# A change to a kernel

A Trainium2 kernel in raw Bass. Each change is traced through the code before it is run; then its result is given, and at the end why.

## The inputs

From the reference program:

~~~python
kernel_name = 'mk_xattn_seq_d4_seqx_r8_3c7c26'
~~~

The reference program's inputs, by name, type and shape:

~~~text
x: float32 [32, 100, 128]
ctx_1024: float32 [32, 1444, 128]
L0_xattn_attn_norm_w: float32 [128]
L0_xattn_to_qkv_w: float32 [128, 3072]
L0_xattn_to_out_w: float32 [1024, 128]
L0_xattn_persist_mem: float32 [16, 16, 64]
L0_xattn_mem_pool_norm_w: float32 [128]
L0_xattn_to_mem_tokens_w: float32 [128, 128]
L0_xattn_ff_norm_w: float32 [128]
L0_xattn_ff_w1: float32 [128, 682]
L0_xattn_ff_b1: float32 [682]
L0_xattn_ff_w2: float32 [341, 128]
L0_xattn_ff_b2: float32 [128]
L1_xattn_Wq: float32 [128, 128]
L1_xattn_bq: float32 [128]
L1_xattn_Wk: float32 [128, 128]
L1_xattn_bk: float32 [128]
L1_xattn_Wv: float32 [128, 128]
L1_xattn_bv: float32 [128]
L1_xattn_Wo: float32 [128, 128]
L1_xattn_bo: float32 [128]
L1_xattn_gamma: float32 [128]
L1_xattn_beta: float32 [128]
L2_xattn_Wq1: float32 [128, 128]
L2_xattn_Wkv1: float32 [128, 256]
L2_xattn_Wo1: float32 [128, 128]
L2_xattn_bo1: float32 [128]
L2_xattn_Wq2: float32 [128, 128]
L2_xattn_Wkv2: float32 [128, 256]
L2_xattn_Wo2: float32 [128, 128]
L2_xattn_bo2: float32 [128]
L2_xattn_Wff1: float32 [128, 1024]
L2_xattn_bff1: float32 [1024]
L2_xattn_Wff2: float32 [512, 128]
L2_xattn_bff2: float32 [128]
L2_xattn_ln1_s: float32 [128]
L2_xattn_ln1_b: float32 [128]
L2_xattn_ln2_s: float32 [128]
L2_xattn_ln2_b: float32 [128]
L2_xattn_ln3_s: float32 [128]
L2_xattn_ln3_b: float32 [128]
~~~

## The kernel

This version passes the check below. Parts that the changes do not touch are left out, as marked.

~~~python
from contextlib import ExitStack
import numpy as np
import concourse.bass as bass
from concourse import mybir
F32 = mybir.dt.float32
BF16 = mybir.dt.bfloat16
ALU = mybir.AluOpType
ACT = mybir.ActivationFunctionType
AX = mybir.AxisListType
B, T, S, D = 32, 100, 1444, 128
H = 16
P = 128
# ... lines 13 to 18 left out
KEYS0 = T + 1 + NPM
E0 = H * DH0
DFF0 = int(D * 4 * 2 / 3)
FF0_TILES = 3
FF0 = -(-DFF0 // FF0_TILES)
FF2_TILES = 4
# ... lines 25 to 32 left out
STREAMS = ["local", "prep1", "cross1", "cross2", "final"]
LIGHT = {
    "bank_l": [
        ("xn", 1, "dve", "local"), ("pool_ms", 1, "dve", "local"), ("mem", 1, "dve", "local"), ("qk", PAIRS, "dve", "local"),
        ("val0", 2, "act", "local"), ("score0", 4, "dve", "local"), ("probT0", 4, "act", "local"), ("oT0", 2, "act", "local"),
        ("out0", 1, "dve", "local"), ("fx0", 1, "dve", "local"), ("ffa", 1, "dve", "local"), ("ffg", 1, "dve", "local"),
        ("ffo", 1, "dve", "local")],
# ... lines 40 to 44 left out
    "bank_s": [
        ("x1T", 1, "act", "prep1"), ("q1", 1, "dve", "prep1"), ("h3T", 1, "dve", "final"), ("lin", 1, "dve", "final"),
        ("gate", 1, "dve", "final"), ("ff2o", 1, "dve", "final"), ("x3T", 1, "act", "final"), ("sc3", 3, "act", "final"),
        ("pT3", 3, "act", "final"), ("out3", 1, "dve", "final"), ("v2", 3, "act", "cross2"), ("k1", 3, "act", "prep1"),
        ("v1", 3, "act", "prep1"), ("max2T", 1, "dve", "cross2"), ("max1T", 1, "dve", "prep1"), ("pv2T", 1, "dve", "cross2"),
        ("o2T", 1, "act", "cross2"), ("out2", 1, "dve", "cross2")],
}
BANK_OF = {name: b for b, table in LIGHT.items() for name, _, _, _ in table}
STREAM_OF = {name: stream for table in LIGHT.values() for name, _, _, stream in table}
READER = {name: reader for table in LIGHT.values() for name, _, reader, _ in table}
NORMS = {"local": ["xs0", "xs_ff"], "cross1": ["xs_l1", "xs_ln1", "xs_ln2"], "final": ["xs_ln3"]}
K_CUTS = [(0, 482), (482, 481), (963, 481)]
TILES = -(-H * T // P)
MSTEPS = TILES * len(K_CUTS)
GROUP = 4
USTEPS = H // GROUP * NC
# ... lines 61 to 79 stand in the diff
            return ctx.enter_context(nc.sbuf_tensor(name, shape, dt))
        sems = {}
        loaded = ctx.enter_context(nc.semaphore("weights_loaded"))
        preset = ctx.enter_context(nc.semaphore("preset"))
# ... lines 84 to 87 left out
        mask0 = sb("mask0", [T, KEYS0])
# ... lines 89 to 95 left out
        w_ff1 = sb("w_ff1", [P, 2 * FF0_TILES * FF0])
        b_ff1 = sb("b_ff1", [FF0, 2 * FF0_TILES])
        w_ff2 = sb("w_ff2", [FF0, FF0_TILES, D])
# ... lines 99 to 105 left out
        wf1 = sb("wf1", [P, 2 * FF2_TILES * D])
        bf1 = sb("bf1", [P, 2 * FF2_TILES])
        wf2 = sb("wf2", [P, FF2_TILES, D])
# ... lines 109 to 112 left out
        x0 = sb("x0", [T, D])
        ctx_buffers = [sb(f"ctxT{n}", [P, S]) for n in range(3)]
        ctxT = {"local": ctx_buffers[0], "cross1": ctx_buffers[0], "prep1": ctx_buffers[1], "final": ctx_buffers[2],
                "cross2": ctx_buffers[2]}
# ... lines 117 to 123 left out
        kbd0 = sb("kbd0", [P, PAIRS, 2, KEYS0])
        val0 = sb("val0", [KEYS0, E0])
        sm = sb("sm", [T, H, KEYS0])
        p3 = sm[:].rearrange("p h k -> p (h k)")[:, 0:S]
# ... lines 128 to 130 left out
        egate = sb("egate", [P, 4, T])
        hid = sb("hid", [P, 4, T])
        vs = sb("vs", [T, D])
        stat = {st: sb("stat_" + st, [P, 64]) for st in ("local", "cross1", "cross2", "final")}
        junk = {st: sb("junk_" + st, [T, D]) for st in ("local", "cross1", "cross2", "final")}
        xs = {st: sb("xs_" + st, [T, D]) for st in NORMS}
        hT = {st: sb("hT_" + st, [P, T]) for st in ("local", "prep1", "cross1", "final")}
        on = {st: sb("on_" + st, [T, D]) for st in ("cross1", "cross2")}
        oT = {st: sb("oT_" + st, [P, T]) for st in ("cross1", "cross2")}
        x1 = sb("x1", [T, D])
# ... lines 141 to 170 left out
        loads = [
# ... lines 172 to 174 left out
            (w_ff1[:], a["w_ff1"]), (b_ff1[:], a["b_ff1"]), (w_ff2[:], a["w_ff2"]), (w1[:], a["w1"]),
# ... lines 176 to 178 left out
            (val0[T + 1:KEYS0, :], a["pm_v"]),
        ]
        with nc.Block() as block:
            @block.sync
            def _(sp):
# ... lines 184 to 186 left out
                for j in range(2):
                    sp.dma_start(kbd0[64 * j:64 * j + 64, :, j, T + 1:KEYS0],
# ... lines 189 to 197 left out
            def _(pool_eng):
# ... lines 199 to 203 left out
        def iteration(batches):
            uses = {b: [(name, i) for name, n, _, stream in table if stream in batches for i in range(n)]
                    for b, table in LIGHT.items()}
            def sem(name):
                base = name.removesuffix("_out")
                if name in READER:
                    name = BANK_OF[name] + "_filled"
                elif base in READER:
                    name = BANK_OF[base] + "_read_" + READER[base]
                if name not in sems:
                    sems[name] = ctx.enter_context(nc.semaphore(name))
                return sems[name]
            def nth(name, n):
                base = name.removesuffix("_out")
                if base not in READER:
                    return sem(name), n
                order = uses[BANK_OF[base]]
                at = order.index((base, n - 1))
                if name in READER:
                    return sem(name), at + 1
                return sem(name), sum(READER[use] == READER[base] for use, _ in order[:at + 1])
# ... lines 225 to 232 left out
            def other(eng, stream, name, n):
                if stream in batches:
                    eng.wait_ge(*nth(name, n))
            def normed_at(name):
# ... lines 237 to 243 stand in the diff
                    def park_queries(L):
                        for n, part in enumerate(("hi", "mid", "lo")):
                            sp.wait_ge(*nth(f"q{L}_{part}", 1))
                            sp.dma_start(q_dram[L][n], qpart[part][:]).then_inc(sem(f"q{L}_parked"), 16)
                    def stack_queries(L):
                        if L == 1:
                            sp.wait_ge(*nth("q1_parked", 48))
                        for t, (_, qp) in enumerate(TERMS):
# ... lines 252 to 255 left out
                    def stack_keys(L, g):
                        for t, (kp, _) in enumerate(TERMS):
# ... lines 258 to 266 left out
                    def local():
                        b = batches["local"]
                        yield 0
                        sp.dma_start(x0[:], a["x"][b]).then_inc(sem("x0_in"), 16)
                        sp.dma_start(ctxT["local"][:], a["ctxT"][b]).then_inc(sem("ctxT_local_in"), 16)
                    def prep1():
                        b = batches["prep1"]
                        yield 0.2
                        sp.dma_start(ctxT["prep1"][:], a["ctxT"][b]).then_inc(sem("ctxT_prep1_in"), 16)
# ... lines 276 to 280 left out
                        for g in range(4):
                            yield 77.7 + 11.4 * g
                            for part in ("hi", "mid", "lo"):
                                sp.wait_ge(*nth(f"k1_{part}", 3))
                            other(sp, "cross2", "score2", NC * (g + 1))
# ... lines 286 to 292 stand in the diff
                            sp.wait_ge(*nth(f"k1_stacked{g}", STACKED))
                    def cross1():
                        b = batches["cross1"]
                        yield 14
                        other(sp, "local", "pool", 1)
# ... lines 298 to 304 stand in the diff
                        yield 7
                        stack_queries(2)
                        for g in range(4):
# ... lines 308 to 310 left out
                            if g == 1:
                                yield 30
                                other(sp, "final", "sc3", 3)
                                sp.dma_start(ctxT["cross2"][:], a["ctxT"][b]).then_inc(sem("ctxT_cross2_in"), 16)
                        yield 63
                        stack_maxima(2)
                    def final():
                        b = batches["final"]
                        yield 0.3
                        sp.dma_start(ctxT["final"][:], a["ctxT"][b]).then_inc(sem("ctxT_final_in"), 16)
                        sp.dma_start(ctxN[:, 0:NFULL, :], a["ctx_main"][b]).then_inc(sem("ctxN_in"), 16)
                        sp.dma_start(ctxN[0:TAIL, NFULL, :], a["ctx_tail"][b]).then_inc(sem("ctxN_in"), 16)
# ... lines 323 to 329 stand in the diff
                def _(pe):
                    mm = nc.tensor.matmul
                    def transpose(name, src, width, rows_, *ready):
# ... lines 333 to 340 left out
                    def key_piece(L, n, wk, stream):
                        pe.wait_ge(*nth(f"ctxT_{stream}_in", 16))
                        bank_free(pe, f"k{L}", n)
                        at, w = K_CUTS[n]
                        mm(bank(f"k{L}", n)[:, 0:w], wk, ctxT[stream][:, at:at + w], start=True, stop=True).then_inc(sem(f"k{L}"), 1)
                    def value_piece(L, n, wv, stream):
                        pe.wait_ge(*nth(f"ctxT_{stream}_in", 16))
                        bank_free(pe, f"v{L}", n)
                        for i in range(4):
                            at, w = CHUNKS[4 * n + i]
                            last = mm(bank(f"v{L}", n)[0:w, i * D:(i + 1) * D], ctxT[stream][:, at:at + w], wv, start=True, stop=True)
                        last.then_inc(sem(f"v{L}"), 1)
                    def row_scores(L, n):
# ... lines 354 to 357 left out
                        elif L == 1:
                            other(pe, "cross2", "max2_read", MSTEPS)
# ... lines 360 to 396 left out
                    def cross(L, tick):
                        for u in range(USTEPS + LAG):
                            yield tick + UTICK * u
# ... lines 400 to 403 left out
                    def pv_rows(L):
                        pe.wait_ge(*nth(f"pv{L}", 4))
                        bank_free(pe, f"pv{L}T")
                        for g in range(4):
                            last = nc.tensor.transpose(bank(f"pv{L}T")[0:T, g * P:(g + 1) * P], pv[:, g * T:(g + 1) * T], ident[:])
# ... lines 409 to 422 stand in the diff
                            bank_free(pe, "qk", p)
                            for n, (w, at) in enumerate(((w_qkv, 0), (w_qkv, E0), (w_rot, 0), (w_rot, E0))):
                                last = mm(bank("qk", p)[:, n * W:(n + 1) * W], w[:, at + p * P:at + (p + 1) * P], xnT[:],
# ... lines 426 to 437 stand in the diff
                                p = 2 * g + i
                                last = mm(bank("score0", g)[0:T, i * 2 * KEYS0:(i + 1) * 2 * KEYS0], qT0[:, p, :],
# ... lines 440 to 446 stand in the diff
                                last = nc.tensor.transpose(bank("probT0", g)[0:KEYS0, i * T:(i + 1) * T], sm[:, 4 * g + i, :],
                                                           ident[0:T, 0:T])
# ... lines 449 to 455 stand in the diff
                                h = 8 * n + i
                                j, k = h % 2, i // 2
# ... lines 458 to 480 stand in the diff
                            last = mm(bank("ffo")[0:T, 0:D], hid[0:FF0, t, :], w_ff2[:, t, :], start=(t == 0), stop=(t == FF0_TILES - 1))
                        last.then_inc(sem("ffo"), 1)
                    def prep1():
# ... lines 484 to 486 left out
                        project("q1", w1[:, 0, :], hT["prep1"][:], D, T, *nth("x1T_out", 1))
                        for n in range(3):
                            yield 45 + 2 * n
                            key_piece(1, n, w1[:, 1, :], "prep1")
                        for n in range(3):
                            yield 52 + 2 * n
                            value_piece(1, n, w1[:, 2, :], "prep1")
# ... lines 494 to 498 left out
                    def cross1():
                        yield from cross(1, 0.5)
# ... lines 501 to 523 left out
                        for g in range(4):
# ... lines 525 to 527 left out
                            for i in range(4):
                                last = nc.tensor.transpose(bank("probTs", g)[0:T, i * T:(i + 1) * T], sm[:, 4 * g + i, 0:T], ident[0:T, 0:T])
# ... lines 530 to 548 left out
                    def cross2():
# ... lines 550 to 563 left out
                    def final():
# ... lines 565 to 577 left out
                        for t in range(FF2_TILES):
                            last = mm(bank("ff2o")[0:T, 0:D], hid[:, t, :], wf2[:, t, :], start=(t == 0), stop=(t == FF2_TILES - 1))
# ... lines 580 to 582 left out
                        for n in range(3):
# ... lines 584 to 589 left out
                            mm(bank("sc3", n)[0:T, 0:w], hT["final"][:], ctxT["final"][:, at:at + w], start=True, stop=True
# ... lines 591 to 606 left out
                    run(local=local, prep1=prep1, cross1=cross1, cross2=cross2, final=final)
                @block.scalar
                def _(act):
# ... lines 610 to 614 left out
                    def key_piece(L, n):
# ... lines 616 to 619 left out
                        if n == 0:
                            if L == 2:
                                other(act, "cross2", "max2_read", MSTEPS)
                                for g in range(4):
                                    other(act, "cross2", f"k2_stacked{g}", STACKED)
                                other(act, "prep1", "k1_lo", 3)
# ... lines 626 to 640 left out
                    def cross(L, tick):
                        scale = float(np.float32(1) / np.sqrt(np.float32(DH))) if L == 1 else 0.125
                        for u in range(USTEPS):
                            yield tick + UTICK * u
# ... lines 645 to 647 left out
                                act.wait_ge(*nth(f"prob{L}_used", u - PROBS + 1))
                            elif L == 2 and u == 0:
                                other(act, "cross1", "prob1_used", USTEPS)
                            nc.scalar.activation(prob[u % PROBS][0:w, :], unit[0:w, u % 2, 0:GROUP * T], ACT.Exp, scale=scale
# ... lines 652 to 673 stand in the diff
                        yield 0.6
                        move("x1T", 0, hT["prep1"][:], bank("x1T")[:, 0:T])
                        for n in range(3):
# ... lines 677 to 681 left out
                    def cross1():
                        yield from cross(1, 0.7)
# ... lines 684 to 687 left out
                        for g in range(4):
                            yield 72 + 1.8 * g
                            act.wait_ge(*nth("scs_out", g + 1))
                            d = sm[:, 4 * g:4 * g + 4, 0:T]
                            nc.scalar.activation(d, d, ACT.Exp, scale=0.125).then_inc(sem("exps"), 1)
                        for g in range(4):
                            yield 78.2 + 1.5 * g
                            if g == 0:
                                other(act, "local", "oT0", 2)
# ... lines 697 to 702 left out
                    def cross2():
# ... lines 704 to 706 left out
                        yield from cross(2, 66.2)
                        yield 118
                        move("o2T", 0, oT["cross2"][:], bank("o2T")[:, 0:T])
                    def final():
                        yield 10.5
                        act.wait_ge(*nth("gate_out", 1))
                        nc.scalar.activation(egate[:], gate[:], ACT.Exp, scale=-GELU).then_inc(sem("eg2"), 1)
                        yield 19
                        move("x3T", 0, hT["final"][:], bank("x3T")[:, 0:T])
# ... lines 716 to 721 left out
                        nc.scalar.activation(p3, p3, ACT.Exp, bias=stat["final"][0:T, 52:53], accum_out=stat["final"][0:T, 53:54]
# ... lines 723 to 732 left out
                    run(local=local, prep1=prep1, cross1=cross1, cross2=cross2, final=final)
                @block.vector
                def _(dve):
                    v = nc.vector
                    steps = [0]
                    def link(ins):
                        steps[0] += 1
                        ins.then_inc(sem("dve_step"), 1)
                        dve.wait_ge(sem("dve_step"), steps[0])
                    def normed(name, src, tick, kind, *ready):
                        st = next(s for s in NORMS if name in NORMS[s])
                        sta = stat[st]
                        yield tick
                        if ready:
                            dve.wait_ge(*ready)
                        if kind == "rms":
                            link(v.tensor_tensor_reduce(junk[st][:], src, src, 1.0 / D, 0.0, ALU.mult, ALU.add, sta[0:T, 11:12]))
                        else:
                            link(v.bn_stats(sta[0:T, 4:10], src))
                            link(v.bn_aggr(sta[0:T, 10:12], sta[0:T, 4:10]))
                        v.tensor_scalar(sta[0:T, 1:2], sta[0:T, 11:12], EPS_RMS if kind == "rms" else EPS_LN, None, ALU.add
                                        ).then_inc(sem("norm_var_" + st), 1)
                        yield tick + 2
                        dve.wait_ge(*nth("norm_rstd_" + st, NORMS[st].index(name) + 1))
                        if kind == "rms":
                            v.tensor_scalar(xs[st][:], src, sta[0:T, 2:3], None, ALU.mult).then_inc(sem("xs_" + st), 1)
                        else:
                            v.tensor_scalar(xs[st][:], src, sta[0:T, 10:11], sta[0:T, 2:3], ALU.subtract, ALU.mult
                                            ).then_inc(sem("xs_" + st), 1)
# ... lines 762 to 771 left out
                    def sums(st, width, tag):
                        for g in range(4):
                            dve.wait_ge(*nth("exp" + tag, g + 1))
                            last = v.tensor_reduce(stat[st][0:T, 32 + 4 * g:36 + 4 * g], sm[:, 4 * g:4 * g + 4, 0:width], AX.X, ALU.add)
                        link(last)
                        v.reciprocal(stat[st][0:T, 32:48], stat[st][0:T, 32:48]).then_inc(sem("rsum" + tag), 1)
                    def add_out(name, dst, res, bias, tag):
                        st = STREAM_OF[name]
                        dve.wait_ge(*nth(name, 1))
                        v.tensor_tensor(junk[st][:], bank(name)[0:T, 0:D], bias, ALU.add).then_inc(sem(name + "_out"), 1)
                        dve.wait_ge(*nth(name + "_out", 1))
                        v.tensor_tensor(dst, junk[st][:], res, ALU.add).then_inc(sem(tag), 1)
                    def split_queries(L):
                        dve.wait_ge(*nth(f"q{L}", 1))
                        if L == 1:
                            v.tensor_scalar(qf[:], bank("q1")[:, 0:T], col("bq"), None, ALU.add).then_inc(sem("q1_out"), 1)
                        else:
                            other(dve, "prep1", "q1_parked", 48)
# ... lines 790 to 793 left out
                        link(v.tensor_tensor(qr[:], qf[:], qpart["hi"][:], ALU.subtract))
# ... lines 795 to 797 left out
                    def query_rows(L):
                        if L == 2:
                            other(dve, "cross2", "max2_read", MSTEPS)
                        v.tensor_tensor(q_rows[L][:], qpart["hi"][:].unsqueeze(1).to_broadcast([P, H, T]), wide(head_mask[:], T),
                                        ALU.mult).then_inc(sem(f"q{L}_rows"), 1)
                    def row_max(L, n):
# ... lines 804 to 806 left out
                        v.tensor_reduce(mx[L][0:w, t, s:s + 1], rowmax[0:w, n % 2, 0:K_CUTS[s][1]], AX.X, ALU.max
                                        ).then_inc(sem(f"max{L}_read"), 1)
                    def row_max_whole(L):
                        full = H * T // P
                        dve.wait_ge(*nth(f"max{L}_read", MSTEPS))
                        v.tensor_reduce(mxm[L][:, 0:full], mx[L][:, 0:full, :], AX.X, ALU.max)
                        v.tensor_reduce(mxm[L][0:H * T - full * P, full:TILES], mx[L][0:H * T - full * P, full:TILES, :], AX.X, ALU.max
                                        ).then_inc(sem(f"max{L}"), 1)
                    def minus_maxima(L):
                        dve.wait_ge(*nth(f"max{L}T", 1))
                        v.tensor_scalar(mrow[L][:], bank(f"max{L}T")[0:TILES, 0:P], -1.0, None, ALU.mult).then_inc(sem(f"max{L}T_out"), 1)
# ... lines 818 to 824 left out
                    def attended(L):
# ... lines 826 to 828 left out
                        link(v.reciprocal(stat[st][0:T, 16:32], view[:, :, DH]))
                        v.tensor_tensor(on[st][:].rearrange("p (h d) -> p h d", d=DH), view[:, :, 0:DH], wide(stat[st][0:T, 16:32], DH),
                                        ALU.mult).then_inc(sem(f"pv{L}T_out"), 1)
                    def gated(bank_lin, bank_gate, tick, m, tiles, biases, tag):
                        yield tick
                        dve.wait_ge(*nth(bank_lin, 1))
                        if tag == "0":
                            other(dve, "final", "ff2o", 1)
                        v.tensor_tensor(hid[0:m, 0:tiles, :], bank(bank_lin)[0:m, 0:tiles * T].rearrange("p (a n) -> p a n", a=tiles),
                                        wide(biases[:, 0:tiles], T), ALU.add).then_inc(sem(bank_lin + "_out"), 1)
                        yield tick + 2
                        dve.wait_ge(*nth(bank_gate, 1))
                        g = gate[0:m, 0:tiles, :]
                        e = egate[0:m, 0:tiles, :]
                        v.tensor_tensor(g, bank(bank_gate)[0:m, 0:tiles * T].rearrange("p (a n) -> p a n", a=tiles),
                                        wide(biases[:, tiles:2 * tiles], T), ALU.add).then_inc(sem(bank_gate + "_out"), 1)
                        dve.wait_ge(*nth(bank_gate + "_out", 1))
# ... lines 846 to 883 stand in the diff
                            s = bank("score0", g)[0:T, 0:4 * KEYS0].rearrange("p (a n) -> p a n", a=4)
                            v.tensor_tensor(sm[:, 4 * g:4 * g + 4, :], s, mask0[:].unsqueeze(1).to_broadcast([T, 4, KEYS0]), ALU.add
# ... lines 886 to 901 stand in the diff
                    def prep1():
                        yield 1.8
                        split_queries(1)
# ... lines 905 to 916 left out
                    def cross1():
# ... lines 918 to 923 left out
                        v.tensor_scalar(oT["cross1"][:], bank("o1T")[:, 0:T], col("bv"), None, ALU.add).then_inc(sem("o1T_out"), 1)
                        yield 56
                        add_out("out1", x3[:], x2_kept[:], row("bo"), "x3")
                        yield from normed("xs_l1", x3[:], 57, "ln", *nth("x3", 1))
                        dve.wait_ge(*normed_at("xs_l1"))
                        link(v.tensor_tensor(junk["cross1"][:], xs["cross1"][:], row("gamma"), ALU.mult))
                        v.tensor_tensor(x3[:], junk["cross1"][:], row("beta"), ALU.add).then_inc(sem("x3b"), 1)
                        yield from normed("xs_ln1", x3[:], 60, "ln", *nth("x3b", 1))
# ... lines 932 to 935 left out
                        other(dve, "local", "out0", 1)
                        v.tensor_tensor(kbds[:], bank("ks")[:, 0:T].unsqueeze(1).to_broadcast([P, H, T]), wide(head_mask[:], T), ALU.mult
                                        ).then_inc(sem("ks_out"), 1)
                        for g in range(4):
                            yield 71 + 1.8 * g
                            dve.wait_ge(*nth("scs", g + 1))
                            if g == 0:
                                other(dve, "local", "probT0", 4)
                            s = bank("scs", g)[0:T, 0:4 * T].rearrange("p (a n) -> p a n", a=4)
                            m = stat["cross1"][0:T, 16 + 4 * g:20 + 4 * g]
                            link(v.tensor_reduce(m, s, AX.X, ALU.max))
                            v.tensor_tensor(sm[:, 4 * g:4 * g + 4, 0:T], s, wide(m, T), ALU.subtract).then_inc(sem("scs_out"), 1)
                        yield 78.5
                        sums("cross1", T, "s")
# ... lines 950 to 952 left out
                        v.tensor_tensor(on["cross1"][:].rearrange("p (h d) -> p h d", d=DH), bank("os")[0:T, 0:D].rearrange("p (h d) -> p h d", d=DH),
                                        wide(stat["cross1"][0:T, 32:48], DH), ALU.mult).then_inc(sem("os_out"), 1)
                        yield 89
                        other(dve, "cross2", "x4_kept", 1)
                        add_out("outs", x4[:], x3[:], row("bo1"), "x4")
                        yield from normed("xs_ln2", x4[:], 90, "ln", *nth("x4", 1))
# ... lines 959 to 963 left out
                    def cross2():
# ... lines 965 to 978 left out
                        other(dve, "final", "x6", 1)
                        add_out("out2", x5[:], x4_kept[:], row("bo2"), "x5")
                    def final():
                        sta = stat["final"]
                        yield from normed("xs_ln3", x5[:], 0.2, "ln")
                        yield 4.5
                        to_hT("h3T", col("ln3_s"), col("ln3_b"))
                        yield from gated("lin", "gate", 7, P, FF2_TILES, bf1[:], "2")
# ... lines 987 to 990 left out
                        v.tensor_reduce(sta[0:T, 52:53], p3, AX.X, ALU.max, negate=True).then_inc(sem("max3"), 1)
                        yield 29
                        dve.wait_ge(*nth("exp3", 1))
                        link(v.reciprocal(sta[0:T, 58:59], sta[0:T, 53:54]))
                        yield 36
                        dve.wait_ge(*nth("out3", 1))
                        v.scalar_tensor_tensor(y[:], bank("out3")[0:T, 0:D], sta[0:T, 58:59], x6[:], ALU.mult, ALU.add).then_inc(sem("out3_out"), 1)
                    run(local=local, prep1=prep1, cross1=cross1, cross2=cross2, final=final)
                @block.gpsimd
                def _(pool_eng):
                    g = nc.gpsimd
                    def rstd(ready, done, dst, src, n, count=1):
                        pool_eng.wait_ge(*nth(ready, count))
                        g.tensor_tensor(dst, src, minus_half[0:n, :], ALU.pow).then_inc(sem(done), 1)
                    def norm_rstd(name):
                        st = next(s for s in NORMS if name in NORMS[s])
                        rstd("norm_var_" + st, "norm_rstd_" + st, stat[st][0:T, 2:3], stat[st][0:T, 1:2], T, NORMS[st].index(name) + 1)
                    def key_piece(L, n):
# ... lines 1009 to 1011 left out
                        pool_eng.wait_ge(*nth(f"k{L}_out", n + 1))
                        pool_eng.wait_ge(*nth(f"k{L}_hi", n + 1))
                        g.tensor_tensor(r, f, hi, ALU.subtract).then_inc(sem(f"k{L}_r"), 1)
                        pool_eng.wait_ge(*nth(f"k{L}_r", n + 1))
# ... lines 1016 to 1035 stand in the diff
                            for j in range(2):
                                pool_eng.wait_ge(*nth("roped", 3 * p + j + 1))
# ... lines 1038 to 1055 stand in the diff
                            key_piece(1, n)
                    def cross1():
                        yield 58
                        norm_rstd("xs_l1")
# ... lines 1060 to 1062 left out
                        norm_rstd("xs_ln2")
                        for n in range(3):
                            yield 99.5 + 2 * n
                            key_piece(2, n)
# ... lines 1067 to 1072 stand in the diff
        for start in range(PRE):
            iteration({stream: start - lag for lag, stream in enumerate(STREAMS) if lag <= start})
        with nc.Fori(PRE, B) as b:
            iteration({stream: b - lag for lag, stream in enumerate(STREAMS)})
        for end in range(1, PRE + 1):
            iteration({stream: B - 1 + end - lag for lag, stream in enumerate(STREAMS) if lag >= end})
def _constants():
    W = T + 1
    inv = (1.0 / 10000.0 ** (np.arange(0, DH0, 2, dtype=np.float32) / np.float32(DH0))).astype(np.float32)
    ang = np.repeat(np.arange(T, dtype=np.float32)[:, None] * inv[None, :], 2, axis=-1).astype(np.float32)
    cos = np.ones((DH0, W), np.float32)
    sin = np.zeros((DH0, W), np.float32)
    cos[:, :T] = np.cos(ang.astype(np.float64)).T
    sin[:, :T] = np.sin(ang.astype(np.float64)).T
    sin[0::2] = -sin[0::2]
    q, k = np.arange(T)[:, None], np.arange(T)[None, :]
    mask = np.zeros((T, KEYS0), np.float32)
    mask[:, :T] = np.where((q >= k) & (q // SEG == k // SEG), 0.0, -1e30)
    mask[:, T] = DH0 ** 0.5 * np.log(float(NM))
    heads = (np.arange(D)[:, None] // DH == np.arange(H)[None, :]).astype(np.float32)
    return {
        "c_ident": np.eye(P, dtype=np.float32), "c_mean": np.full((P, P), 1.0 / D, np.float32),
        "c_cos": np.tile(cos, (2, 2)), "c_sin": np.tile(sin, (2, 2)), "c_mask": mask, "c_head_mask": heads,
    }
def _padded(x, n, axis=-1):
    shape = list(x.shape)
    shape[axis] = n
    out = np.zeros(shape, x.dtype)
    out[tuple(slice(0, k) for k in x.shape)] = x
    return out
def kernel(**inputs):
    import concourse.bacc as _bacc
    from concourse import mybir as _mybir
    from concourse.bass_utils import run_bass_kernel_spmd as _run
    i = {k: np.asarray(v) for k, v in inputs.items()}
# ... lines 1108 to 1114 left out
    n0 = FF0_TILES * FF0
    data = {
        "x": i["x"], "ctx_main": main, "ctx_tail": tail,
        "ctxT": np.concatenate([main.transpose(0, 3, 2, 1).reshape(B, D, NFULL * P), tail.transpose(0, 2, 1)], axis=2),
        "cols": np.stack([i["L0_xattn_attn_norm_w"], i["L0_xattn_mem_pool_norm_w"], i["L0_xattn_ff_norm_w"], i["L1_xattn_bq"],
                          i["L1_xattn_bk"], i["L1_xattn_bv"]] + [i[f"L2_xattn_ln{n}_{c}"] for n in (1, 2, 3) for c in "sb"], axis=1),
        "rows": np.tile(np.concatenate([i["L0_xattn_ff_b2"], i["L1_xattn_bo"], i["L1_xattn_gamma"], i["L1_xattn_beta"],
# ... lines 1122 to 1125 left out
        "w_ff1": np.concatenate([_padded(ff1[:, :DFF0], n0), _padded(ff1[:, DFF0:], n0)], axis=1),
        "b_ff1": np.concatenate([_padded(ffb[:DFF0], n0), _padded(ffb[DFF0:], n0)]).reshape(2 * FF0_TILES, FF0).T,
        "w_ff2": _padded(i["L0_xattn_ff_w2"], n0, 0).reshape(FF0_TILES, FF0, D).transpose(1, 0, 2),
        "w1": np.stack([i[f"L1_xattn_W{c}"].T for c in "qkvo"], axis=1),
        "wq1": i["L2_xattn_Wq1"], "wkv1": i["L2_xattn_Wkv1"], "wo1": i["L2_xattn_Wo1"],
        "wq2": i["L2_xattn_Wq2"], "wkv2": i["L2_xattn_Wkv2"], "wo2": i["L2_xattn_Wo2"],
        "wf1": i["L2_xattn_Wff1"], "bf1": i["L2_xattn_bff1"].reshape(2 * FF2_TILES, P).T,
        "wf2": i["L2_xattn_Wff2"].reshape(FF2_TILES, P, D).transpose(1, 0, 2),
# ... lines 1134 to 1139 left out
    for name, arr in data.items():
        arr = np.ascontiguousarray(arr)
# ... lines 1142 to 1146 left out
~~~

## The check

Each version is built for the chip and then run in the instruction-level simulator with its race detector on. The run must end, and the outputs must be finite and agree with the reference within bounds. A version can fail by a data race, a semaphore race, a deadlock, NaN or inf, wrong values, a read of memory that it has not written, or a refusal by the build. The simulator fills memory that was never written with NaN and refuses most reads of bytes that still belong to an earlier tile.

## Change 1, to the kernel above

~~~diff
--- before.py
+++ after.py
@@ -61,19 +61,28 @@
 STACKED = 16 * len(TERMS) * 2
 PROBS = 4
 UTICK = 0.95
-A0 = 8
 LAG = 2
 PRE = len(STREAMS) - 1
-def merged(*streams):
-    live = [[next(s), n, s] for n, s in enumerate(streams)]
+PLACES = {
+    "local": ([0, 2, 11, 14, 28, 32, 44, 53, 57, 63, 72], [8, 10, 19, 22, 36, 40, 52, 61, 65, 71, 80]),
+    "prep1": ([0, 6, 45, 51, 52, 58, 61, 114, 118], [0, 6, 45, 51, 52, 58, 61, 114, 118]),
+    "cross1": ([0, 20, 48, 52, 56, 64, 70, 79, 89, 98, 105], [0, 20, 48, 52, 56, 64, 70, 79, 89, 98, 105]),
+    "cross2": ([0, 20, 42, 46, 60, 64, 66, 90, 114, 120], [0, 20, 42, 46, 60, 64, 66, 90, 114, 120]),
+    "final": ([0, 4, 12, 17, 20, 25, 29, 34, 38], [0, 4, 12, 17, 20, 25, 29, 34, 38]),
+}
+LAST = 1000.0
+def place(stream, tick):
+    return tick if tick >= LAST else float(np.interp(tick, *PLACES[stream]))
+def merged(streams):
+    live = [[place(name, next(steps)), n, name, steps] for n, (name, steps) in enumerate(streams)]
     while live:
         first = min(live, key=lambda e: e[:2])
-        tick = next(first[2], None)
+        tick = next(first[3], None)
         if tick is None:
             live.remove(first)
         else:
-            assert tick >= first[0], (tick, first[0])
-            first[0] = tick
+            assert place(first[2], tick) >= first[0], (first[2], tick)
+            first[0] = place(first[2], tick)
 def xattn_program(nc, a):
     with ExitStack() as ctx:
         def sb(name, shape, dt=F32):
@@ -237,7 +246,7 @@
                 stream = next(s for s in NORMS if name in NORMS[s])
                 return nth("xs_" + stream, NORMS[stream].index(name) + 1)
             def run(**streams):
-                merged(*[streams[s]() for s in STREAMS if s in batches and s in streams])
+                merged([(s, streams[s]()) for s in STREAMS if s in batches and s in streams])
             with nc.Block() as block:
                 @block.sync
                 def _(sp):
@@ -286,7 +295,7 @@
                             stack_keys(1, g)
                         yield 117
                         stack_maxima(1)
-                        yield 121
+                        yield LAST
                         sp.wait_ge(*nth("q1_stacked", STACKED))
                         sp.wait_ge(*nth("max1_stacked", 32))
                         for g in range(4):
@@ -298,7 +307,7 @@
                         sp.dma_start(ctxT["cross1"][:], a["ctxT"][b]).then_inc(sem("ctxT_cross1_in"), 16)
                         yield 98
                         park_queries(2)
-                        yield 121
+                        yield LAST
                         sp.wait_ge(*nth("q2_parked", 48))
                     def cross2():
                         b = batches["cross2"]
@@ -323,7 +332,7 @@
                         yield 37
                         sp.wait_ge(*nth("out3_out", 1))
                         sp.dma_start(a["out"][b], y[:]).then_inc(sem("stored"), 16)
-                        yield 121
+                        yield LAST
                         sp.wait_ge(*nth("stored", 16))
                     run(local=local, prep1=prep1, cross1=cross1, cross2=cross2, final=final)
                 @block.tensor
@@ -409,14 +418,14 @@
                         last.then_inc(sem(f"pv{L}T"), 1)
                     def local():
                         W = T + 1
-                        yield A0 + 5
+                        yield 5
                         transpose("xn", xs["local"][:], D, T, *normed_at("xs0"))
-                        yield A0 + 6
+                        yield 6
                         project("pool_ms", ones_mean[:], pool[:, 1:2], P, 1, *nth("pool_sq", 1))
-                        yield A0 + 10
+                        yield 10
                         project("mem", w_mem[:], pool[:, 3:4], P, 1, *nth("pool_normed", 1))
                         for p in range(PAIRS):
-                            yield A0 + 12 + 2 * p
+                            yield 12 + 2 * p
                             if p == 0:
                                 pe.wait_ge(*nth("xn_out", 1))
                                 pe.wait_ge(*nth("mem_out", 1))
@@ -426,12 +435,12 @@
                                           start=True, stop=True)
                             last.then_inc(sem("qk"), 1)
                         for n in range(2):
-                            yield A0 + 28 + 2 * n
+                            yield 28 + 2 * n
                             bank_free(pe, "val0", n)
                             mm(bank("val0", n)[0:W, :], xnT[:], w_qkv[:, 2 * E0 + n * 512:2 * E0 + (n + 1) * 512],
                                start=True, stop=True).then_inc(sem("val0"), 1)
                         for g in range(4):
-                            yield A0 + 32 + 2 * g
+                            yield 32 + 2 * g
                             pe.wait_ge(*nth("roped", 3 * (2 * g + 2)))
                             bank_free(pe, "score0", g)
                             for i in range(2):
@@ -440,7 +449,7 @@
                                           kbd0[:, p].rearrange("p j k -> p (j k)"), start=True, stop=True)
                             last.then_inc(sem("score0"), 1)
                         for g in range(4):
-                            yield A0 + 45 + 2 * g
+                            yield 40 + 2 * g
                             pe.wait_ge(*nth("prob0", g + 1))
                             bank_free(pe, "probT0", g)
                             for i in range(4):
@@ -449,7 +458,7 @@
                             last.then_inc(sem("probT0"), 1)
                         pe.wait_ge(*nth("val0_out", 2))
                         for n in range(2):
-                            yield A0 + 53 + 2 * n
+                            yield 48 + 2 * n
                             pe.wait_ge(*nth("probT0_out", 2 * n + 2))
                             bank_free(pe, "oT0", n)
                             for i in range(8):
@@ -458,23 +467,23 @@
                                 last = mm(bank("oT0", n)[64 * j:64 * j + 64, k * T:(k + 1) * T], val0[:, h * DH0:(h + 1) * DH0],
                                           probT[0:KEYS0, h, :], start=True, stop=True)
                             last.then_inc(sem("oT0"), 1)
-                        yield A0 + 57
+                        yield 57
                         pe.wait_ge(*nth("oT0_out", 2))
                         bank_free(pe, "out0")
                         for p in range(PAIRS):
                             last = mm(bank("out0")[0:T, 0:D], oT0[:, p, :], w_out0[:, p, :], start=(p == 0), stop=(p == PAIRS - 1))
                         last.then_inc(sem("out0"), 1)
-                        yield A0 + 62
+                        yield 62
                         transpose("fx0", xs["local"][:], D, T, *normed_at("xs_ff"))
                         for n, name in enumerate(("ffa", "ffg")):
-                            yield A0 + 64 + 2 * n
+                            yield 64 + 2 * n
                             pe.wait_ge(*nth("fx0_out", 1))
                             bank_free(pe, name)
                             for t in range(FF0_TILES):
                                 at = (n * FF0_TILES + t) * FF0
                                 last = mm(bank(name)[0:FF0, t * T:(t + 1) * T], w_ff1[:, at:at + FF0], hT["local"][:], start=True, stop=True)
                             last.then_inc(sem(name), 1)
-                        yield A0 + 71
+                        yield 71
                         pe.wait_ge(*nth("hid0", 1))
                         bank_free(pe, "ffo")
                         for t in range(FF0_TILES):
@@ -652,22 +661,22 @@
                                                  ).then_inc(sem(f"prob{L}"), 1)
                     def local():
                         for n in range(2):
-                            yield A0 + 29 + 2 * n
+                            yield 29 + 2 * n
                             move("val0", n, val0[0:T + 1, n * 512:(n + 1) * 512], bank("val0", n)[0:T + 1, :])
                         for g in range(4):
-                            yield A0 + 35 + 2 * g
+                            yield 34.5 + 2 * g
                             act.wait_ge(*nth("shifted0", g + 1))
                             d = sm[:, 4 * g:4 * g + 4, :]
                             nc.scalar.activation(d, d, ACT.Exp, scale=0.125).then_inc(sem("exp0"), 1)
                         for g in range(4):
-                            yield A0 + 46 + 2 * g
+                            yield 41 + 2 * g
                             if g == 0:
                                 other(act, "final", "out3", 1)
                             move("probT0", g, probT[0:KEYS0, 4 * g:4 * g + 4, :], four(bank("probT0", g)[0:KEYS0]))
                         for n in range(2):
-                            yield A0 + 54 + 2 * n
+                            yield 49 + 2 * n
                             move("oT0", n, oT0[:, 4 * n:4 * n + 4, :], four(bank("oT0", n)))
-                        yield A0 + 68
+                        yield 68
                         act.wait_ge(*nth("ffg_out", 1))
                         nc.scalar.activation(egate[0:FF0, 0:FF0_TILES, :], gate[0:FF0, 0:FF0_TILES, :], ACT.Exp, scale=-1.0).then_inc(sem("eg0"), 1)
                     def prep1():
@@ -846,38 +855,41 @@
                         v.tensor_tensor(hid[0:m, 0:tiles, :], hid[0:m, 0:tiles, :], g, ALU.mult)
                         yield tick + 4
                         dve.wait_ge(*nth("eg" + tag, 1))
-                        link(v.tensor_scalar(e, e, 1.0, None, ALU.add))
-                        link(v.reciprocal(e, e))
-                        v.tensor_tensor(hid[0:m, 0:tiles, :], hid[0:m, 0:tiles, :], e, ALU.mult).then_inc(sem("hid" + tag), 1)
+                        v.tensor_scalar(e, e, 1.0, None, ALU.add).then_inc(sem("divisor" + tag), 1)
                     def local():
                         sta = stat["local"]
-                        yield from normed("xs0", x0[:], A0 + 2, "rms", *nth("x0_in", 16))
+                        yield from normed("xs0", x0[:], 2, "rms", *nth("x0_in", 16))
                         dve.wait_ge(*nth("ctxT_local_in", 16))
                         link(v.tensor_reduce(pool[:, 2:3], ctxT["local"][:], AX.X, ALU.add))
                         v.tensor_scalar(pool[:, 0:1], pool[:, 2:3], 1.0 / S, None, ALU.mult).then_inc(sem("pool"), 1)
-                        yield A0 + 6
+                        yield 6
                         dve.wait_ge(*nth("xn", 1))
                         v.tensor_scalar(xnT[:, 0:T], bank("xn")[:, 0:T], col("attn_norm"), None, ALU.mult).then_inc(sem("xn_out"), 1)
-                        yield A0 + 7
+                        yield 7
                         dve.wait_ge(*nth("pool_ms", 1))
                         v.tensor_scalar(pool[:, 4:5], bank("pool_ms")[:, 0:1], EPS_RMS, None, ALU.add).then_inc(sem("pool_ms_out"), 1)
-                        yield A0 + 9
+                        yield 9
                         dve.wait_ge(*nth("pool_rstd", 1))
                         v.tensor_scalar(pool[:, 3:4], pool[:, 0:1], pool[:, 5:6], col("mem_norm"), ALU.mult, ALU.mult
                                         ).then_inc(sem("pool_normed"), 1)
-                        yield A0 + 11
+                        yield 11
                         dve.wait_ge(*nth("mem", 1))
                         v.tensor_copy(xnT[:, T:T + 1], bank("mem")[:, 0:1]).then_inc(sem("mem_out"), 1)
                         W = T + 1
                         for p in range(PAIRS):
-                            yield A0 + 13 + 2 * p
+                            yield 13 + 2 * p
                             dve.wait_ge(*nth("qk", p + 1))
                             if p >= 2:
                                 dve.wait_ge(*nth("roped", 3 * (p - 1)))
                             v.tensor_tensor(rope_a[:, p % 2, :], bank("qk", p)[:, 0:2 * W], cos2[:], ALU.mult)
                             v.tensor_tensor(rope_b[:, p % 2, :], bank("qk", p)[:, 2 * W:4 * W], sin2[:], ALU.mult).then_inc(sem("qk_out"), 1)
-                        for g in range(4):
-                            yield A0 + 33 + 2 * g
+                        def group_sums(g):
+                            dve.wait_ge(*nth("exp0", g + 1))
+                            r = sta[0:T, 32 + 4 * g:36 + 4 * g]
+                            link(v.tensor_reduce(r, sm[:, 4 * g:4 * g + 4, :], AX.X, ALU.add))
+                            v.reciprocal(r, r).then_inc(sem("rsum0"), 1)
+                        for g in range(4):
+                            yield 33 + 2 * g
                             dve.wait_ge(*nth("score0", g + 1))
                             if g == 0:
                                 other(dve, "final", "pT3", 3)
@@ -886,16 +898,19 @@
                                             ).then_inc(sem("score0_out"), 1)
                             dve.wait_ge(*nth("score0_out", g + 1))
                             v.tensor_reduce(sta[0:T, 16 + 4 * g:20 + 4 * g], sm[:, 4 * g:4 * g + 4, :], AX.X, ALU.max).then_inc(sem("max0"), 1)
-                        yield A0 + 42
-                        sums("local", KEYS0, "0")
-                        yield A0 + 58
+                            if g:
+                                yield 34.8 + 2 * g
+                                group_sums(g - 1)
+                        yield 42
+                        group_sums(3)
+                        yield 58
                         dve.wait_ge(*nth("out0", 1))
                         v.tensor_tensor(x1[:], bank("out0")[0:T, 0:D], x0[:], ALU.add).then_inc(sem("out0_out"), 1)
-                        yield from normed("xs_ff", x1[:], A0 + 59, "rms", *nth("out0_out", 1))
-                        yield A0 + 63
+                        yield from normed("xs_ff", x1[:], 59, "rms", *nth("out0_out", 1))
+                        yield 63
                         to_hT("fx0", col("ff_norm"))
-                        yield from gated("ffa", "ffg", A0 + 65, FF0, FF0_TILES, b_ff1[:], "0")
-                        yield A0 + 71.5
+                        yield from gated("ffa", "ffg", 65, FF0, FF0_TILES, b_ff1[:], "0")
+                        yield 71.5
                         other(dve, "prep1", "x2_kept", 1)
                         other(dve, "prep1", "x1T", 1)
                         add_out("ffo", x2[:], x1[:], row("ff_b2"), "x2")
@@ -1016,20 +1031,24 @@
                         g.tensor_copy(mid_, r).then_inc(sem(f"k{L}_mid"), 1)
                         pool_eng.wait_ge(*nth(f"k{L}_mid", n + 1))
                         g.tensor_tensor(lo, r, mid_, ALU.subtract).then_inc(sem(f"k{L}_lo"), 1)
+                    def gated(tag, m, tiles):
+                        pool_eng.wait_ge(*nth("divisor" + tag, 1))
+                        h = hid[0:m, 0:tiles, :]
+                        g.tensor_tensor(h, h, egate[0:m, 0:tiles, :], ALU.divide).then_inc(sem("hid" + tag), 1)
                     def by_head(t):
                         return t.unsqueeze(2).to_broadcast([T, 4, KEYS0])
                     def local():
                         sta = stat["local"]
-                        yield A0 + 3
+                        yield 3
                         norm_rstd("xs0")
-                        yield A0 + 5.5
+                        yield 5.5
                         pool_eng.wait_ge(*nth("pool", 1))
                         g.tensor_tensor(pool[:, 1:2], pool[:, 0:1], pool[:, 0:1], ALU.mult).then_inc(sem("pool_sq"), 1)
-                        yield A0 + 8
+                        yield 8
                         rstd("pool_ms_out", "pool_rstd", pool[:, 5:6], pool[:, 4:5], P)
                         W = T + 1
                         for p in range(PAIRS):
-                            yield A0 + 14 + 2 * p
+                            yield 14 + 2 * p
                             pool_eng.wait_ge(*nth("qk_out", p + 1))
                             ra, rb = rope_a[:, p % 2, :], rope_b[:, p % 2, :]
                             g.tensor_tensor(qT0[:, p, :], ra[:, 0:T], rb[:, 0:T], ALU.add).then_inc(sem("roped"), 1)
@@ -1038,18 +1057,24 @@
                                 q = slice(64 * j, 64 * j + 64)
                                 g.tensor_tensor(kbd0[q, p, j, 0:W], ra[q, W:2 * W], rb[q, W:2 * W], ALU.add).then_inc(sem("roped"), 1)
                             pool_eng.wait_ge(*nth("roped", 3 * p + 3))
+                        def normalised(n):
+                            pool_eng.wait_ge(*nth("rsum0", n + 1))
+                            d = sm[:, 4 * n:4 * n + 4, :]
+                            g.tensor_tensor(d, d, by_head(sta[0:T, 32 + 4 * n:36 + 4 * n]), ALU.mult).then_inc(sem("prob0"), 1)
                         for n in range(4):
-                            yield A0 + 34 + 2 * n
+                            yield 33.8 + 2 * n
                             pool_eng.wait_ge(*nth("max0", n + 1))
                             d = sm[:, 4 * n:4 * n + 4, :]
                             g.tensor_tensor(d, d, by_head(sta[0:T, 16 + 4 * n:20 + 4 * n]), ALU.subtract).then_inc(sem("shifted0"), 1)
-                        for n in range(4):
-                            yield A0 + 44 + n
-                            pool_eng.wait_ge(*nth("rsum0", 1))
-                            d = sm[:, 4 * n:4 * n + 4, :]
-                            g.tensor_tensor(d, d, by_head(sta[0:T, 32 + 4 * n:36 + 4 * n]), ALU.mult).then_inc(sem("prob0"), 1)
-                        yield A0 + 60
+                            if n:
+                                yield 35.2 + 2 * n
+                                normalised(n - 1)
+                        yield 42.5
+                        normalised(3)
+                        yield 60
                         norm_rstd("xs_ff")
+                        yield 70
+                        gated("0", FF0, FF0_TILES)
                     def prep1():
                         for n in range(3):
                             yield 47 + 2 * n
@@ -1067,6 +1092,8 @@
                     def final():
                         yield 1.2
                         norm_rstd("xs_ln3")
+                        yield 13
+                        gated("2", P, FF2_TILES)
                     run(local=local, prep1=prep1, cross1=cross1, final=final)
             used = [s.num for s in sems.values()]
             nc.all_engine_barrier(sems_to_clear=range(min(used), max(used) + 1))
~~~

### Trace

1. Diff in order.
 - `PLACES`/`place`/`merged`: ticks map through `np.interp`; `LAST` = 1000 bypasses it. `run` passes named pairs.
 - SP: three `yield 121` become `yield LAST`.
 - PE local: `A0` dropped; probT0 45+2g to 40+2g, oT0 53+2n to 48+2n.
 - Act local: exp0 35+2g to 34.5+2g; probT0 46 to 41; oT0 54 to 49.
 - DVE `gated`: reciprocal and final multiply removed; `divisor{tag}` added on the add.
 - DVE local: `sums("local",…,"0")` becomes `group_sums(g)`, with four `rsum0` increments.
 - Pool: new `gated` (divide, `hid{tag}`) at local 70 and final 13; `normalised(n)` interleaved with the subtracts.

2. Does the map keep the old positions? Local points are 0→8, 2→10, 11→19 up to 72→80, always +8. The other streams map onto themselves. Largest printed ticks: local 71.5, prep1 117, cross1 103.5, final 37, cross2 118. For cross2 on PE, 49 steps of 0.95 past about 66 give 112.6. All lie inside their ranges, so nothing printed is clamped.

3. Does the assert fire? DVE local: 33; 35, 36.8; 37, 38.8; 39, 40.8; 42; 58; 59, 61; 63; 65, 67, 69; 71.5. Pool local: 3, 5.5, 8, 14..28 (PAIRS 8), 33.8; 35.8, 37.2; 37.8, 39.2; 39.8, 41.2; 42.5; 60; 70. PE: 5, 6, 10, 12..26, 28, 30, 32..38, 40..46, 48, 50, 57, 62, 64, 66, 71. Act: 29, 31, 34.5..40.5, 41..47, 49, 51, 68. Every sequence rises.

4. SP's local `yield 0` did not carry `A0`, so the x0 and ctxT loads really move from 0 to 8. They now follow cross2's `stack_queries(2)` at 7 and any prep1 query parking before 8. Could SP stall on something behind `x0_in`? DVE first waits for `x0_in` at placed 10. `split_queries(1)`, which feeds the parts parked for q1, is at 1.8. The cross1 load into the same ctxT buffer sits at 14 behind `other(sp, "local", "pool", 1)`, and `pool` follows the reduction that reads the local copy. That order holds.

5. Softmax pipeline, first trip (unplaced ticks). DVE 33: score0 ≥ 1, sm heads 0-3, `max0`=1. Pool 33.8: max0 ≥ 1, subtract, `shifted0`=1. Act 34.5: shifted0 ≥ 1, exp, `exp0`=1. DVE 35: group 1, `max0`=2; 36.8: `group_sums(0)` waits exp0 ≥ 1. Pool 35.8: `shifted0`=2; 37.2: `normalised(0)` waits rsum0 ≥ 1, then `prob0`=1. PE 40 waits prob0 ≥ 1.

6. Middle and last trips. DVE 38.8 waits exp0 ≥ 2 (act 36.5), giving rsum0=2; pool 39.2 gives prob0=2; PE 42 needs 2. DVE 40.8 needs exp0 3 (act 38.5); pool 41.2 gives prob0=3; PE 44 needs 3. DVE 42 needs exp0 4 (act 40.5), whose shifted0 4 comes from pool 39.8; pool 42.5 gives prob0=4; PE 46 needs 4. Every producer has the earlier tick, so this chain has no cycle.

7. Do other streams close a cycle? Placed pool order is 45.2 `normalised(0)`, 47 `key_piece(1,0)`, 47.2 `normalised(1)`, 47.8 subtract 3, 49 `key_piece(1,1)`, 49.2 `normalised(2)`, 50.5 `normalised(3)`, 51 `key_piece(1,2)`. The key pieces need PE's k1 at 45, 47 and 49. PE's probT0 waits at 48, 50, 52 and 54 need pool 45.2, 47.2, 49.2 and 50.5. PE's k1 at 49 sits behind the wait at 48, which pool 45.2 meets. Act's k1 moves are left out; their yields are untouched by the diff.

8. sm races. A group passes DVE add, DVE max, pool subtract, act exp, DVE sum, pool multiply, PE transpose, each hop on a semaphore. `group_sums` links the reduce before the reciprocal of `r`, and `rsum0` rides on the reciprocal, so pool's write also follows the sum's read. Different groups touch disjoint columns of sm, and stat columns 16:32 and 32:48 stay apart. The cross1 reuse of sm waits `other(dve, "local", "probT0", 4)`; final's p3 is guarded by `pT3`.

9. Bank order. score0, probT0, oT0 and out0 all lie in `bank_l`, used by local alone; PE still issues score0 ×4, probT0 ×4, oT0 ×2, as `uses` lists them. oT0 at 48 needs probT0_out ≥ 2 (act 43); at 50 it needs 4 (act 47). Act's oT0 moves at 49 and 51 follow. The probT overwrite waits final `out3`, and act reaches it at placed 49, after final's 36. Cross1's reuse still waits `other(act, "local", "oT0", 2)`.

10. `gated` across engines. Is `hid *= g`, which has no increment, finished when `divisor` fires? The Trainium skill's TensorE and ScalarE page states that VectorE queues are strict FIFO, and the VectorE page says the next op waits for the pipe to empty after each DVE op, though it warns that is no data-visibility fence. The signal here is not a bare sequencer instruction: it is the completion of a later DVE op that was itself held for `eg`. The rope pair uses the same shape: the rope_a product has no increment and pool reads it after `qk_out` on rope_b. The earlier hid add is covered by its own position before the awaited `gate_out`. So pool's reads of hid and egate follow the writes.

11. egate and hid reuse. Pool's final divide must finish before local work overwrites them. Chain: divide → `hid2` → PE ff2o → DVE `other(dve, "final", "ff2o", 1)` in the tag "0" call → ffg_out → act writes egate. Closed, on the evident condition that PE's unseen final lines still wait `hid2`.

12. Placement of the divides. Final: pool 13 waits `divisor2` (DVE 11, behind eg2 at act 10.5). PE's ff2o tick is not printed and may precede 13. Pool before 13 has only 1.2 and 11, which need DVE output from at most 10, so PE waiting there still ends. Local: DVE 77, pool 78, PE 79 for ffo; cross1's pool work at 58 and near 61 is before that, and the k2 pieces come at 99.5.

13. Legality and values. The divide operands are fp32 in SBUF, partitions 0:114 or 0:128, in place, and pool touches no PSUM. Pool already runs `ALU.pow` in a `tensor_tensor`; the Trainium skill does not say whether divide is accepted. Numerator/(1+exp) equals the former product with the reciprocal, and an infinite divisor gives 0 either way. egate holds the sum in rows 0:m and tiles 0:tiles, exactly what pool reads.

14. Counts. `rsum0` has four increments and four waits, 1..4; nothing printed still waits for the single old one. `sums` remains for cross1 with tag "s". Two new semaphores come from the same dictionary and join the cleared range. Final waits at `LAST` keep stream order.

15. Weighing: no fault found. The riskiest new access is pool's read of hid and egate, closed by `pool_eng.wait_ge(*nth("divisor" + tag, 1))`. Residual risk is the divide op on this engine and hidden yields. The forecast is a pass.

Verdict before the run: it passes the check (chance of passing: 85 in 100).

### Result

The version was refused by the build.

~~~text
AssertionError: tensor_tensor on nc.gpsimd: divide with in0 dt.float32, in1 dt.float32 and out dt.float32 has no Pool-engine datapath: with a floating-point out the Pool engine runs only pow, or add, subtract and mult on floating-point inputs (neuron-cc: NCC_IBIR766 "the Pool engine only supports pow/add/subtract/mult for float TensorTensor", or NCC_IXCG966 / NCC_IXCG083 when in0 is a 32- or 64-bit integer); use nc.vector.tensor_tensor
  line 249, in run: merged([(s, streams[s]()) for s in STREAMS if s in batches and s in streams])
  line 80, in merged: tick = next(first[3], None)
  line 1077, in local: gated("0", FF0, FF0_TILES)
  line 1037, in gated: g.tensor_tensor(h, h, egate[0:m, 0:tiles, :], ALU.divide).then_inc(sem("hid" + tag), 1)
~~~

## Trying a fix

The message refuses `ALU.divide` in a `tensor_tensor` on `nc.gpsimd`: with a floating-point output that engine runs only pow, add, subtract and mult. Its line 1037 is the operation in the new Pool `gated`, reached at line 1077 from `gated("0", FF0, FF0_TILES)`. `hid` and `egate` are both F32. Step 13 named divide as a risk but let it pass. Change 1 removed `link(v.reciprocal(e, e))` and put the division on Pool. The final stream's `gated("2", P, FF2_TILES)` calls the same line and would fail likewise. A repair has to supply an accepted operation that gives the same value. Taking the reciprocal on the Vector engine before `divisor` and multiplying on Pool does this, needs no new constant, and keeps the last product on Pool, as the change intended.

~~~diff
--- before.py
+++ after.py
@@ -856,5 +856,6 @@
                         yield tick + 4
                         dve.wait_ge(*nth("eg" + tag, 1))
-                        v.tensor_scalar(e, e, 1.0, None, ALU.add).then_inc(sem("divisor" + tag), 1)
+                        link(v.tensor_scalar(e, e, 1.0, None, ALU.add))
+                        v.reciprocal(e, e).then_inc(sem("divisor" + tag), 1)
                     def local():
                         sta = stat["local"]
@@ -1035,5 +1036,5 @@
                         pool_eng.wait_ge(*nth("divisor" + tag, 1))
                         h = hid[0:m, 0:tiles, :]
-                        g.tensor_tensor(h, h, egate[0:m, 0:tiles, :], ALU.divide).then_inc(sem("hid" + tag), 1)
+                        g.tensor_tensor(h, h, egate[0:m, 0:tiles, :], ALU.mult).then_inc(sem("hid" + tag), 1)
                     def by_head(t):
                         return t.unsqueeze(2).to_broadcast([T, 4, KEYS0])
~~~

Pool then runs mult on F32 operands, as it already does in `normalised`. `link` orders the add before the in-place reciprocal, and `divisor` rides on the reciprocal, so Pool reads the finished factor and the earlier product in `hid`. Each `divisor` and `hid` semaphore still has one increment per trip. An infinite sum still gives a zero factor. The refusal may have hidden a race or a cycle through left-out lines, though the printed order shows none, so a pass is likely. Chance of passing: 85 in 100.

The patched version passed the check.

The run confirms that the reciprocal on the Vector engine and the mult on Pool pass the check; nothing was run on a chip. The patch cures the refusal for both tags. It gives up the part of change 1 that took the reciprocal off the Vector engine, adding one `link` wait there, and keeps the last product on Pool. The code shows no other Pool divide to mend.

## Why change 1 failed

The rule comes from the message: with a floating-point output, a Pool `tensor_tensor` runs pow, or add, subtract and mult on floating-point inputs. `sb` defaults to `F32`, so both operands of the new helper and its output fall under it. No semaphore, tick or schedule plays a part. Before the change, a Vector reciprocal and a Vector multiply formed the quotient, so Pool was never asked to divide.

On a chip. The build refuses this version, so no program exists and nothing reaches a chip.

The trace in hindsight. Step 13 went wrong. It took Pool's accepted `ALU.pow` as support for divide and moved on to values, and step 15 kept divide only as residual risk. Pow being accepted says nothing about divide. The printed Pool `tensor_tensor` calls use pow, mult, add and subtract; divide appears nowhere else in the printed kernel. The replaced code formed its quotient by `v.reciprocal` and a multiply. Those are warnings in the code; the rule itself needs knowledge of the builder.

Step 15 also misplaced the risk. It called the read of `hid` and `egate` the riskiest new access, when the new operator was the less supported item. The patched version keeps that read behind `divisor` and passes.

Step 10 credits the wrong page in part: in the Trainium skill, the strict FIFO order of the VectorE queue is on the TensorE and PSUM pages.

Step 7's list of the placed Pool order leaves out subtract 2, which falls at 37.8 + 8 = 45.8, between `normalised(0)` and `key_piece(1,0)`. Neither slip bears on this refusal.

To carry over. When a change moves elementwise work to `nc.gpsimd.tensor_tensor`, check the ALU op together with the dtypes before any ordering: by the message, a floating-point out allows only pow, or add, subtract and mult on floating-point inputs, so an accepted `ALU.pow` does not vouch for `ALU.divide`.
